# A change to a kernel

A Trainium2 kernel in raw Bass. Each change is traced through the code before it is run; then its result is given, and at the end why.

## The inputs

From the reference program:

~~~python
kernel_name = 'mk_decoder_postln_d1_seqx_r8_27a9ef'
~~~

The reference program's inputs, by name, type and shape:

~~~text
x: float32 [32, 128, 128]
ctx_1024: float32 [32, 128, 128]
L0_attn_W_in: float32 [512, 128]
L0_attn_conv_w: float32 [256, 1, 4]
L0_attn_conv_b: float32 [256]
L0_attn_W_x: float32 [96, 256]
L0_attn_W_dt: float32 [256, 64]
L0_attn_b_dt: float32 [256]
L0_attn_A_log: float32 [256, 16]
L0_attn_D_skip: float32 [256]
L0_attn_W_out: float32 [128, 256]
L0_xattn_W_Q: float32 [128, 128]
L0_xattn_W_K: float32 [128, 128]
L0_xattn_W_V: float32 [128, 128]
L0_xattn_W_O: float32 [128, 128]
L0_ffn_w_red: float32 [128, 16]
L0_ffn_wg: float32 [8, 16]
L0_ffn_w1: float32 [8, 128, 512]
L0_ffn_b1: float32 [8, 512]
L0_ffn_w2: float32 [8, 512, 128]
L0_ffn_b2: float32 [8, 128]
~~~

## The kernel

This version passes the check below. Parts that the changes do not touch are left out, as marked.

~~~python
from contextlib import ExitStack
import numpy as np
import concourse.bass as bass
from concourse import mybir
ALU = mybir.AluOpType
ACT = mybir.ActivationFunctionType
AX = mybir.AxisListType
F32 = mybir.dt.float32
BF16 = mybir.dt.bfloat16
I32 = mybir.dt.int32
U32 = mybir.dt.uint32
P = 128
NSEQ = 32
UB = 4
UN = NSEQ // UB
UT = UB * P
H, DH = 8, 16
HV = H // 2
EI, NST, RANK = 256, 16, 64
NE, FF = 8, 512
FC = FF // P
TOK = NSEQ * P
CAP = 2 * TOK
WROW = FF + FC
ROW = P + 2
NT = TOK // P + NE - 1
GT = 3
NG = NT // GT
QR = P // UB
EPS = 1e-5
def at_least(eng, sem, n):
    if isinstance(n, int) and n <= 0:
        return
    eng.wait_ge(sem, n)
class Chain:
    def __init__(self, eng, sem):
        self.eng, self.sem, self.done, self.n = eng, sem, 0, 0
    def __call__(self, ins):
        self.n += 1
        ins.then_inc(self.sem, 1)
        self.eng.wait_ge(self.sem, self.done + self.n)
    def enter(self, rounds, per_round):
        self.before, self.per_round = self.done + self.n, per_round
        self.done, self.n = self.before + rounds * per_round, 0
    def leave(self, rounds):
        assert self.n == self.per_round, f"a round has {self.n} steps"
        self.done, self.n = self.before + rounds * self.per_round, 0
def decoder_program(nc, x_t, x_tok, ctx_t, wz_t, wx_t, wdt_t, small, a_log, wout_t, wqkvo_t,
                    wred_t, wg, w1b, w2, b2, consts, out):
    ctx = ExitStack()
    with ctx:
        def sb(name, shape, dt=F32):
            return ctx.enter_context(nc.sbuf_tensor(name, shape, dt))
        def sem(name):
            return ctx.enter_context(nc.semaphore(name))
        lists = nc.dram_tensor("expert_lists", [(NE + 1) * CAP, ROW], F32, kind="Internal").ap()
        bias_parts = nc.dram_tensor("bias_parts", [3, NE * P], BF16, kind="Internal").ap()
        ps = ctx.enter_context(nc.psum_tensor("ps", [P, 8, 512], F32))
        W0, W1, W2, CT = ps[:, 4, :], ps[:, 5, :], ps[:, 6, :], ps[:, 7, :]
        wz = sb("wz", [P, EI]); wx = sb("wx", [P, 2, 96]); wdt = sb("wdt", [RANK, EI])
        sm = sb("sm", [P, 4])
        alog = sb("alog", [P, 2, NST]); wout = sb("wout", [P, 2, P])
        wqkvo = sb("wqkvo", [P, 4, P]); wred = sb("wred", [16, P]); wgs = sb("wgs", [NE, 16])
        w2s = sb("w2s", [P, NE * FC * P])
        CW = 2 * P + HV + 32 + 4 + UN + 39 * 8 + 4
        cst = sb("cst", [P, CW])
        o = 0
        ident = cst[:, o:o + P]; o += P
        before_f = cst[:, o:o + P]; o += P
        hmask = cst[:, o:o + HV]; o += HV
        rank = cst[:, o:o + UB * NE]; o += UB * NE
        ids = cst[:, o:o + UB]; o += UB
        base = cst[:, o:o + UN]; o += UN
        tnum = cst[0:1, o:o + NT * NE]; o += NT * NE
        ones_c = cst[:, o:o + 1]; o += 4
        ones_b = sb("ones_b", [P, P], BF16); before = sb("before", [P, P], BF16)
        ones3 = sb("ones3", [P, P], BF16)
        ones_f = sb("ones_f", [P, P])
        mh = sb("mh", [P, 4])
        dbc = sb("dbc", [P, 96]); dlt = sb("dlt", [RANK, 1])
        v = sb("v", [P, 14, 2]); dn = sb("dn", [P, 8, 2 * NST])
        yd = sb("yd", [P, 2, P]); wsum = sb("wsum", [P, 2, P])
        wr = sb("wr", [P, NE]); g8 = sb("g8", [NE, 20]); wgT = sb("wgT", [16, NE])
        xt = sb("xt", [P, 2, UT]); xk = sb("xk", [P, 2, UT]); ct_in = sb("ct_in", [P, 2, UT])
        zs = sb("zs", [P, 2, UT]); sg = sb("sg", [P, 2, UT]); g = sb("g", [P, 2, UT])
        xs = sb("xs", [P, UB, P]); st = sb("st", [P, UB, 6]); mv = sb("mv", [P, 4, UB])
# ... lines 87 to 91 left out
        VW = H * (2 * DH + DH)
# ... lines 93 to 95 left out
        re = sb("re", [P, 2, P]); ctT = sb("ctT", [P, UB, P])
        x2 = sb("x2", [P, 2, UB, ROW]); x2T = sb("x2T", [P, UB, P])
        df = sb("df", [P, UB, NE]); er = sb("er", [P, UB, NE]); rk = sb("rk", [P, UB, NE])
        r4 = sb("r4", [P, 6, UB]); oh = sb("oh", [P, UB, NE], BF16)
        seen = sb("seen", [P, 2, NE], BF16); cu = sb("cu", [P, NE]); pr = sb("pr", [P, UB, NE])
        idx = sb("idx", [P, 2, UB], U32)
        pad = sb("pad", [P, ROW]); tailx = sb("tailx", [QR, UB], U32)
        tb = sb("tb", [1, 12, NT]); cn = sb("cn", [P, 8, NE]); cni = sb("cni", [1, NE], I32)
        ge = sb("ge", [1, 2, NT * NE]); tab = sb("tab", [1, 2, NT], I32); pad_at = sb("pad_at", [1, NE], I32)
        BW = NE
        bf = sb("bf", [P, 3, BW]); bp = sb("bp", [P, 3, BW], BF16)
        bias = sb("bias", [P, NE * P], BF16)
        NX = 2 * GT
        xr = sb("xr", [P, NX, ROW]); w1t = sb("w1t", [P, NX, WROW]); xrT = sb("xrT", [P, GT, P])
        hp = sb("hp", [P, GT, FF]); hT = sb("hT", [P, GT, FF])
        rsd = sb("rsd", [P, NX, P]); ot = sb("ot", [P, NX, P])
        tix = sb("tix", [P, NX], U32)
        tnew = sb("tnew", [P, NX], U32)
        st3 = sb("st3", [P, NX, 6]); mv3 = sb("mv3", [P, 4, NX])
        ve3 = sb("ve3", [P, NX]); rs3 = sb("rs3", [P, NX]); nb3 = sb("nb3", [P, NX])
        S = {n: sem(n) for n in (
            "consts_in weights_in experts_in bias_in bias_out bias_back memset_done ones_done mix_rows mix_rows_copied "
            "delta_pre delta_raw exp_a exp_b ln_c dax yd_ready router_norm router_pow wg_turned wgT_ready "
            "router_mm "
            "z_ready z_copied z_scaled gate_ready g_ready mixed ln1_var ln1_rstd ln1_shift x1_ready x1_kept x1T_ready "
            "x1T_copied q_ready qbd_ready k_ready k_copied v_ready v_copied "
            "scores shifted exp_ready summed recip_ready attn_ready ctx_ready ctx_copied "
            "proj ln2_sum ln2_var ln2_rstd ln2_shift x2_ready x2T_ready x2T_copied logits diff_ready "
            "gate_exp onehot pos_ready idx_ready pads_out pad_ready counts table_ready "
            "dve act pool rowT rowT_copied hidden biased gelu y_ready res_ready var3 rstd3 "
            "shift3 out_ready ids_kept").split()}
        xt_in = [sem(f"xt_in{p}") for p in range(2)]
        xk_in = [sem(f"xk_in{p}") for p in range(2)]
        ct_in_s = [sem(f"ctx_in{p}") for p in range(2)]
        rows_out = [sem(f"rows_out{k}") for k in range(2 * UB)]
        rows_in = [sem(f"rows_in{k}") for k in range(NX)]
        w1_in = [sem(f"w1_in{k}") for k in range(NX)]
        final_out = [sem(f"final_out{k}") for k in range(NX)]
        def schedule(unit):
            for a in range(-2, UN + 2):
                unit(a)
        def mixer_out(u):
            return ps[:, 2, :] if u == 0 else W0
        def real(u):
            return 0 <= u < UN
        def schedule2(eng, group, chain=None, per_round=0):
            for n in range(5):
                group(n, n // 2, n % 2)
            with eng.Fori(2, NG // 2 - 1) as k:
                if chain:
                    chain.enter(k - 2, per_round)
                group(2 * k + 1, k, 1)
                group(2 * k + 2, k + 1, 0)
                if chain:
                    chain.leave(NG // 2 - 3)
            for n in range(NG - 2, NG + 2):
                group(n, n // 2, n % 2)
        block = ctx.enter_context(nc.Block())
        @block.sync
        def _(sp):
            def load(n):
                par, cols = n % 2, bass.ds(n * UT, UT)
                at_least(sp, S["z_ready"], 2 * (n - 1))
                sp.dma_start(xt[:, par, :], x_t[:, cols]).then_inc(xt_in[par], 16)
                at_least(sp, S["ln1_var"], n - 1)
                sp.dma_start(xk[:, par, :], x_tok[:, cols]).then_inc(xk_in[par], 16)
                at_least(sp, S["v_ready"], n - 1)
                sp.dma_start(ct_in[:, par, :], ctx_t[:, cols]).then_inc(ct_in_s[par], 16)
            sp.dma_start(wx[:, :, :], wx_t).then_inc(S["consts_in"], 16)
            sp.dma_start(wdt[:, :], wdt_t).then_inc(S["consts_in"], 16)
            sp.dma_start(sm[:, :], small).then_inc(S["consts_in"], 16)
            sp.dma_start(alog[:, :, :], a_log).then_inc(S["consts_in"], 16)
            sp.dma_start(cst[:, :], consts).then_inc(S["consts_in"], 16)
            sp.dma_start(wz[:, :], wz_t).then_inc(S["weights_in"], 16)
            load(0)
            sp.dma_start(wout[:, :, :], wout_t).then_inc(S["weights_in"], 16)
            sp.dma_start(wqkvo[:, :, :], wqkvo_t).then_inc(S["weights_in"], 16)
            sp.dma_start(wred[:, :], wred_t).then_inc(S["weights_in"], 16)
            sp.dma_start(wgs[:, :], wg).then_inc(S["weights_in"], 16)
            load(1)
            sp.dma_start(bf[:, 0, :], b2).then_inc(S["bias_in"], 16)
            sp.dma_start(w2s[:, :], w2).then_inc(S["experts_in"], 16)
            sp.wait_ge(S["bias_out"], 1)
            sp.dma_start(bias_parts.rearrange("k (p f) -> p k f", p=P), bp[:, :, :]).then_inc(S["bias_back"], 16)
            sp.wait_ge(S["bias_back"], 16)
            sp.wait_ge(S["memset_done"], 4)
            sp.dma_start(bias[0:3, :], bias_parts).then_inc(S["bias_back"], 16)
            for n in range(2, UN):
                load(n)
            sp.wait_ge(S["pad_ready"], 1)
            sp.wait_ge(S["counts"], 2)
            for e in range(NE // 2):
                at = sp.value_load(pad_at[0:1, e:e + 1], min_val=0, max_val=NE * CAP)
                sp.dma_start(lists[bass.ds(at, P), :], pad[:, :]).then_inc(S["pads_out"], 16)
            sp.wait_ge(S["table_ready"], 1)
            first = sp.value_load(tab[0:1, 0, 0:1], min_val=0, max_val=NE * CAP)
# ... lines 192 to 194 left out
            def group(n, k, par):
                if isinstance(n, int) and n >= NG:
                    return
                for s in range(GT):
# ... lines 199 to 204 left out
                    else:
                        at = sp.value_load(tab[0:1, 0, bass.ds(t, 1)], min_val=0, max_val=NE * CAP)
                    sp.dma_start(xr[:, slot, :], lists[bass.ds(at, P), :]).then_inc(rows_in[slot], 16)
                    row = at // CAP * P
                    sp.dma_start(w1t[:, slot, :], w1b[bass.ds(row, P), :]).then_inc(w1_in[slot], 16)
            group(0, 0, 0)
            group(1, 0, 1)
# ... lines 212 to 216 left out
        def _(pe):
            mm, tr = nc.tensor.matmul, nc.tensor.transpose
            pe.wait_ge(S["consts_in"], 80)
            pe.wait_ge(S["ones_done"], 1)
            for c in range(2):
                mm(W0[:, 0:96], ones_f[:, :], wx[:, c, :], start=(c == 0), stop=(c == 1))
            for c in range(2):
                last = mm(W1[0:RANK, 0:1], wx[:, c, 0:RANK], ones_f[:, 0:1], start=(c == 0), stop=(c == 1))
            last.then_inc(S["mix_rows"], 1)
            pe.wait_ge(S["mix_rows_copied"], 1)
            for c in range(2):
                last = mm(W2[:, c:c + 1], wdt[:, c * P:(c + 1) * P], dlt[:, :], start=True, stop=True)
            last.then_inc(S["delta_raw"], 1)
            def router():
                pe.wait_ge(S["router_norm"], 2)
                pe.wait_ge(S["weights_in"], 80)
                tr(CT[0:16, 0:NE], g8[:, 0:16], ident[0:NE, 0:NE]).then_inc(S["wg_turned"], 1)
                pe.wait_ge(S["wgT_ready"], 1)
                mm(CT[:, 16:16 + NE], wred[:, :], wgT[:, :], start=True, stop=True).then_inc(S["router_mm"], 1)
            def front(u):
                if real(u):
                    par = u % 2
                    at_least(pe, S["ln1_var"], u)
                    at_least(pe, S["x2T_copied"], u - 3)
                    mm(W0, wz[:, 0:P], xt[:, par, :], start=True, stop=True).then_inc(S["z_ready"], 1)
            def back(u):
                if real(u):
                    par = u % 2
                    pe.wait_ge(xt_in[par], (u // 2 + 1) * 16)
                    if u == 0:
                        pe.wait_ge(S["weights_in"], 80)
                    at_least(pe, S["z_copied"], 2 * u)
                    at_least(pe, S["v_copied"], u - 1)
                    mm(W1, wz[:, P:2 * P], xt[:, par, :], start=True, stop=True).then_inc(S["z_ready"], 1)
            def mix(u):
                if real(u):
                    pe.wait_ge(S["g_ready"], u + 1)
                    for b in range(UB):
                        for c in range(2):
                            last = mm(mixer_out(u)[:, b * P:(b + 1) * P], g[:, c, b * P:(b + 1) * P], wout[:, c, :],
                                      start=(c == 0), stop=(c == 1))
                    last.then_inc(S["mixed"], 1)
            def turn_x1(u):
                if real(u):
                    pe.wait_ge(S["x1_ready"], u + 1)
                    pe.wait_ge(S["z_copied"], 2 * min(u + 2, UN))
                    for b in range(UB):
                        last = tr(W1[:, b * P:(b + 1) * P], x1[:, b, :], ident)
                    last.then_inc(S["x1T_ready"], 1)
            def keys(u):
                if real(u):
                    pe.wait_ge(S["x1T_copied"], u + 1)
                    pe.wait_ge(ct_in_s[u % 2], (u // 2 + 1) * 16)
                    mm(W1, wqkvo[:, 1, :], ct_in[:, u % 2, :], start=True, stop=True).then_inc(S["k_ready"], 1)
            def queries(u):
                if real(u):
                    pe.wait_ge(S["x1T_copied"], u + 1)
                    at_least(pe, S["ln2_sum"], u - 1)
                    if u == 0:
                        pe.wait_ge(S["router_mm"], 1)
                    mm(W2, wqkvo[:, 0, :], x1T[:, :], start=True, stop=True).then_inc(S["q_ready"], 1)
            def values(u):
                if real(u):
                    pe.wait_ge(S["k_copied"], u + 1)
                    for b in range(UB):
                        last = mm(W1[:, b * P:(b + 1) * P], ct_in[:, u % 2, b * P:(b + 1) * P],
                                  wqkvo[:, 2, :], start=True, stop=True)
                    last.then_inc(S["v_ready"], 1)
# ... lines 285 to 298 left out
            def head_sum(u, j):
                if real(u):
                    pe.wait_ge(S["exp_ready"], UB * u + j + 1)
                    for h in range(H):
                        last = mm(ps[:, 2 * (j % 2), 0:P], ident, E[:, j, h, :], start=(h == 0), stop=(h == H - 1))
                    last.then_inc(S["summed"], 1)
# ... lines 305 to 326 left out
            def turn_x2(u):
                if real(u):
                    pe.wait_ge(S["x2_ready"], u + 1)
                    pe.wait_ge(S["ln1_var"], min(u + 4, UN))
                    for t in range(UB):
                        last = tr(W0[:, t * P:(t + 1) * P], x2[:, u % 2, t, 0:P], ident)
                    last.then_inc(S["x2T_ready"], 1)
            def route_logits(u):
                if real(u):
                    pe.wait_ge(S["x2T_copied"], u + 1)
                    pe.wait_ge(S["qbd_ready"], min(u + 3, UN))
                    pe.wait_ge(S["ln2_sum"], u + 1)
                    for t in range(UB):
                        last = mm(W2[:, t * NE:(t + 1) * NE], x2T[:, t, :], wr[:, :], start=True, stop=True)
                    last.then_inc(S["logits"], 1)
# ... lines 342 to 377 left out
                head_sum(a, 0)
                positions(a - 2)
                project(a - 1)
            schedule(unit)
            pe.wait_ge(S["idx_ready"], UN)
            mm(W0[:, 0:NE], ones_b[:, :], seen[:, 1, :], start=True, stop=True).then_inc(S["counts"], 1)
            XT = ps[:, 0, 0:P]
            pe.wait_ge(S["table_ready"], 1)
            pe.wait_ge(S["experts_in"], 16)
            pe.wait_ge(S["bias_back"], 32)
            def turn_rows(t, k, slot):
                pe.wait_ge(rows_in[slot], 16 * (k + 1))
                at_least(pe, S["rowT_copied"], t)
                tr(XT, xr[:, slot, 0:P], ident).then_inc(S["rowT"], 1)
            turn_rows(0, 0, 0)
            def group(n, k, par):
                whole = isinstance(n, int)
                for s in range(GT):
                    t = n * GT + s
                    if not whole or t < NT:
                        slot = par * GT + s
                        pe.wait_ge(w1_in[slot], 16 * (k + 1))
                        if not whole or t >= GT:
                            at_least(pe, S["biased"], t - GT + 1)
                        pe.wait_ge(S["rowT_copied"], t + 1)
                        for c in range(FC):
                            last = mm(ps[:, 1 + s, c * P:(c + 1) * P], w1t[:, slot, c * P:(c + 1) * P],
                                      xrT[:, s, :], start=True, stop=True)
                        last.then_inc(S["hidden"], 1)
                    if not whole or t + 1 < NT:
                        if s < 2:
                            turn_rows(t + 1, k, par * GT + s + 1)
                        else:
                            turn_rows(t + 1, k if par == 0 else k + 1, (1 - par) * GT)
                    if not whole or (2 <= t < NT + 2):
                        sc = (s - 2) % GT
                        e = pe.value_load(tab[0:1, 1, bass.ds(t - 2, 1)], min_val=0, max_val=NE - 1)
                        Y = ps[:, 4 + (par * GT + s) % 2, 0:P]
                        if not whole or t > 3:
                            at_least(pe, S["res_ready"], t - 3)
                        mm(Y, ones3[:, :], bias[:, bass.ds(e * P, P)], start=True, stop=False)
                        pe.wait_ge(S["gelu"], t - 1)
                        for c in range(FC):
                            last = mm(Y, hT[:, sc, c * P:(c + 1) * P], w2s[:, bass.ds(e * FF + c * P, P)],
                                      start=False, stop=(c == FC - 1))
                        last.then_inc(S["y_ready"], 1)
            schedule2(pe, group)
        @block.scalar
        def _(act):
            A = nc.scalar.activation
            link = Chain(act, S["act"])
            act.wait_ge(S["consts_in"], 80)
            link(A(dn[:, 0, :], alog[:, :, :].rearrange("p c n -> p (c n)"), ACT.Exp))
            act.wait_ge(S["delta_pre"], 1)
# ... lines 432 to 436 left out
            def exps(u, j):
                if real(u):
                    act.wait_ge(S["shifted"], UB * u + j + 1)
                    A(E[:, j, :, :], E[:, j, :, :], ACT.Exp).then_inc(S["exp_ready"], 1)
            def z_copy(u):
                if real(u):
                    act.wait_ge(S["z_ready"], 2 * u + 2)
                    at_least(act, S["g_ready"], u)
                    if u < 2:
                        A(sg[:, :, :], ps[:, 4:6, :], ACT.Tanh, scale=0.5).then_inc(S["gate_ready"], 1)
                    else:
                        A(zs[:, :, :], ps[:, 4:6, :], ACT.Identity).then_inc(S["z_copied"], 1)
            def z_tanh(u):
                if real(u) and u >= 2:
                    A(sg[:, :, :], ps[:, 4:6, :], ACT.Tanh, scale=0.5).then_inc(S["z_copied"], 1)
            def gate(u):
                if real(u) and u >= 2:
                    act.wait_ge(S["z_copied"], 2 * u + 2)
                    A(sg[:, :, :], sg[:, :, :], ACT.Identity, bias=ones_c).then_inc(S["gate_ready"], 1)
            def normed_x1(u):
                if real(u):
                    act.wait_ge(S["ln1_shift"], u + 1)
                    at_least(act, S["x1T_ready"], u)
                    at_least(act, S["x1_kept"], u)
                    for b in range(UB):
                        last = A(x1[:, b, :], xs[:, b, :], ACT.Identity, bias=nb[:, b:b + 1], scale=rs[:, b:b + 1])
                    last.then_inc(S["x1_ready"], 1)
            def copy_x1T(u):
                if real(u):
                    act.wait_ge(S["x1T_ready"], u + 1)
                    at_least(act, S["q_ready"], u)
                    A(x1T[:, :], W1, ACT.Identity).then_inc(S["x1T_copied"], 1)
            def head_queries(u):
                if real(u):
                    act.wait_ge(S["q_ready"], u + 1)
                    at_least(act, S["scores"], UB * (u - 1))
                    for v_ in range(HV):
                        last = A(qbd[:, u % 2, v_, :, :], W2, ACT.Identity, scale=hmask[:, v_:v_ + 1])
                    last.then_inc(S["qbd_ready"], 1)
            def copy_keys(u):
                if real(u):
                    act.wait_ge(S["k_ready"], u + 1)
                    at_least(act, S["scores"], UB * u)
                    A(kt[:, :, :], W1, ACT.Identity).then_inc(S["k_copied"], 1)
            def copy_values(u):
                if real(u):
                    act.wait_ge(S["v_ready"], u + 1)
                    at_least(act, S["ctx_ready"], UB * (u - 1))
                    if u < 2:
                        act.wait_ge(S["memset_done"], 5)
                    A(vbd[:, u % 2, :, :].rearrange("p b (h w) -> p b h w", w=3 * DH)[:, :, :, 0:DH],
                      W1, ACT.Identity).then_inc(S["v_copied"], 1)
            def copy_context(u):
                if real(u):
                    act.wait_ge(S["ctx_ready"], UB * (u + 1))
                    at_least(act, S["proj"], u)
                    A(ctT[:, :, :], CT, ACT.Identity).then_inc(S["ctx_copied"], 1)
            def normed_x2(u):
                if real(u):
# ... lines 496 to 504 left out
            def copy_x2T(u):
                if real(u):
                    act.wait_ge(S["x2T_ready"], u + 1)
                    at_least(act, S["logits"], u)
                    A(x2T[:, :, :], W0, ACT.Identity).then_inc(S["x2T_copied"], 1)
            def route_exp(u):
                if real(u):
                    act.wait_ge(S["diff_ready"], u + 1)
                    A(er[:, :, :], df[:, :, :], ACT.Exp).then_inc(S["gate_exp"], 1)
# ... lines 514 to 532 left out
            for e in range(NE // 2, NE):
                at = act.value_load(pad_at[0:1, e:e + 1], min_val=0, max_val=NE * CAP)
                act.dma_start(lists[bass.ds(at, P), :], pad[:, :]).then_inc(S["pads_out"], 16)
            def copy_rows(t, n, s, slot):
                act.wait_ge(S["rowT"], t + 1)
                if not isinstance(t, int) or t >= GT:
                    at_least(act, S["hidden"], t - GT + 1)
                if not isinstance(t, int) or t >= NX:
                    at_least(act, S["ids_kept"], n - 1)
                A(tnew[:, slot:slot + 1], xr[:, slot, P + 1:ROW], ACT.Identity)
                A(xrT[:, s, :], ps[:, 0, 0:P], ACT.Identity).then_inc(S["rowT_copied"], 1)
            copy_rows(0, 0, 0, 0)
            def group(n, k, par):
# ... lines 546 to 564 left out
        def _(dve):
            V = nc.vector
# ... lines 567 to 575 left out
            V.tensor_copy(pad[:, P:P + 1], pad[:, 0:1]).then_inc(S["pad_ready"], 1)
            dve.wait_ge(S["consts_in"], 80)
            link(V.tensor_copy(before[:, :], before_f))
            dve.wait_ge(S["mix_rows"], 1)
            V.tensor_copy(dbc[:, :], W0[:, 0:96])
            V.tensor_copy(dlt[:, :], W1[0:RANK, 0:1]).then_inc(S["mix_rows_copied"], 1)
            dve.wait_ge(S["delta_raw"], 1)
            link(V.tensor_tensor(v[:, 0, :], W2[:, 0:2], sm[:, 0:2], ALU.add))
            link(V.tensor_scalar(v[:, 1, :], v[:, 0, :], -1.0, None, ALU.mult))
            V.tensor_tensor(v[:, 2, :], v[:, 0, :], v[:, 1, :], ALU.min).then_inc(S["delta_pre"], 1)
            dve.wait_ge(S["exp_a"], 1)
            V.tensor_scalar(v[:, 4, :], v[:, 3, :], 1.0, None, ALU.add).then_inc(S["exp_b"], 1)
            dve.wait_ge(S["weights_in"], 80)
            link(V.tensor_tensor(g8[:, 0:16], wgs[:, :], wgs[:, :], ALU.mult))
            V.tensor_reduce(g8[:, 16:17], g8[:, 0:16], AX.X, ALU.add).then_inc(S["router_norm"], 1)
            dve.wait_ge(S["ln_c"], 1)
            dve.wait_ge(S["exp_b"], 1)
# ... lines 593 to 603 left out
            link(V.tensor_tensor(dn3[:, 1], dn3[:, 0], delta, ALU.mult))
            V.tensor_scalar(dn[:, 2, :], dn[:, 1, :], -1.0, None, ALU.mult).then_inc(S["dax"], 1)
            link(V.tensor_tensor(dn[:, 4, 0:NST], dbc[:, RANK:RANK + NST], dbc[:, RANK + NST:96], ALU.mult))
            pw3 = pw[:, :, :].rearrange("p (c n) t -> p c n t", c=2)
# ... lines 608 to 624 left out
            def router():
                dve.wait_ge(S["router_pow"], 1)
                link(V.tensor_scalar(g8[:, 18:19], g8[:, 17:18], 1e-4, None, ALU.max))
                link(V.reciprocal(g8[:, 18:19], g8[:, 18:19]))
                V.tensor_scalar(g8[:, 0:16], wgs[:, :], g8[:, 18:19], None, ALU.mult).then_inc(S["router_norm"], 1)
                dve.wait_ge(S["wg_turned"], 1)
                V.tensor_copy(wgT[:, :], CT[0:16, 0:NE]).then_inc(S["wgT_ready"], 1)
                dve.wait_ge(S["router_mm"], 1)
                link(V.tensor_copy(wr[:, :], CT[:, 16:16 + NE]))
                dve.wait_ge(S["bias_in"], 16)
                for n in range(3):
                    link(V.tensor_copy(bp[:, n, :], bf[:, n, :]))
                    if n < 2:
                        link(V.tensor_tensor(bf[:, n + 1, :], bf[:, n, :], bp[:, n, :], ALU.subtract))
                V.tensor_copy(pr[:, 0, :], wr[:, :]).then_inc(S["bias_out"], 1)
            def variance(st, mv, ve, done):
                V.tensor_tensor(mv[:, 1], st[:, :, 1], st[:, :, 4], ALU.subtract)
                link(V.scalar_tensor_tensor(mv[:, 2], st[:, :, 2], P * EPS, st[:, :, 5], ALU.add, ALU.add))
                V.scalar_tensor_tensor(mv[:, 0], mv[:, 1], 0.5, st[:, :, 1], ALU.mult, ALU.subtract)
                link(V.scalar_tensor_tensor(mv[:, 3], mv[:, 1], 0.25, mv[:, 1], ALU.mult, ALU.mult))
                V.scalar_tensor_tensor(ve, mv[:, 2], 1.0 / P, mv[:, 3], ALU.mult, ALU.add).then_inc(done, 1)
            def layer_norm(xs, st, mv, ve, done):
                for b in range(UB):
                    last = V.bn_stats(st[:, b, :], xs[:, b, :])
                link(last)
                variance(st, mv, ve[:, :], done)
            lg = W2[:, 0:UB * NE].rearrange("p (t e) -> p t e", t=UB)
            pos = ps[:, 3, 0:UB * NE].rearrange("p (t e) -> p t e", t=UB)
            def maximum(u, j):
                if real(u):
                    dve.wait_ge(S["scores"], UB * u + j + 1)
                    pp = 2 * (j % 2)
                    link(V.tensor_reduce(mx[:, j % 2, :], ps[:, pp:pp + 2, :].rearrange("p g (h q) -> p q (g h)", h=4),
                                         AX.X, ALU.max))
            def shift(u, j):
                if real(u):
                    pp = 2 * (j % 2)
                    at_least(dve, S["ctx_ready"], UB * u + j - 3)
                    V.tensor_tensor(E[:, j, :, :], ps[:, pp:pp + 2, :].rearrange("p g (h q) -> p (g h) q", h=4),
                                    mx[:, j % 2, :].unsqueeze(1).to_broadcast([P, H, P]),
                                    ALU.subtract).then_inc(S["shifted"], 1)
            def inverse(u, j):
                if real(u):
                    i = UB * u + j
                    dve.wait_ge(S["summed"], i + 1)
                    at_least(dve, S["attn_ready"], i - 1)
                    V.reciprocal(re[:, j % 2, :], ps[:, 2 * (j % 2), 0:P]).then_inc(S["recip_ready"], 1)
            def last_weights():
                jj = UB - 1
                dve.wait_ge(S["recip_ready"], UB * UN)
                V.tensor_tensor(E[:, jj, :, :], E[:, jj, :, :],
                                re[:, jj % 2, :].unsqueeze(1).to_broadcast([P, H, P]), ALU.mult)
                dve.wait_ge(S["attn_ready"], UB * UN - 1)
                V.tensor_copy(mx[0:1, 0, 0:1], re[0:1, jj % 2, 0:1]).then_inc(S["attn_ready"], 1)
            def early_gate(u):
                dve.wait_ge(S["gate_ready"], u + 1)
                V.scalar_tensor_tensor(zs[:, :, :], sg[:, :, :], 1.0, ps[:, 4:6, :], ALU.add,
                                       ALU.mult).then_inc(S["z_copied"], 2)
            def ln1(u):
                if real(u):
                    dve.wait_ge(S["mixed"], u + 1)
                    dve.wait_ge(xk_in[u % 2], 16 * (u // 2 + 1))
                    at_least(dve, S["x1_ready"], u)
                    link(V.tensor_tensor(xs[:, :, :], mixer_out(u).rearrange("p (b d) -> p b d", b=UB),
                                         xk[:, u % 2, :].rearrange("p (b d) -> p b d", b=UB), ALU.add))
                    layer_norm(xs, st, mv, ve, S["ln1_var"])
            def keep_x1(u):
                if real(u):
                    dve.wait_ge(S["x1_ready"], u + 1)
                    V.tensor_copy(x1r[:, u % 2, :, :], x1[:, :, :]).then_inc(S["x1_kept"], 1)
            def ln2(u):
                if real(u):
# ... lines 697 to 699 left out
                    V.tensor_tensor(xs2[:, :, :], W2.rearrange("p (b d) -> p b d", b=UB),
                                    x1r[:, u % 2, :, :], ALU.add).then_inc(S["ln2_sum"], 1)
                    dve.wait_ge(S["ln2_sum"], u + 1)
                    layer_norm(xs2, st2, mv2, ve2, S["ln2_var"])
            def best_logit(u):
                if real(u):
                    dve.wait_ge(S["logits"], u + 1)
                    link(V.tensor_reduce(r4[:, 0, :], lg, AX.X, ALU.max))
                    V.tensor_tensor(df[:, :, :], lg, r4[:, 0, :].unsqueeze(2).to_broadcast([P, UB, NE]),
                                    ALU.subtract).then_inc(S["diff_ready"], 1)
# ... lines 710 to 720 left out
            def own_positions(u):
                if real(u):
                    dve.wait_ge(S["pos_ready"], u + 1)
                    link(V.tensor_tensor(pr[:, :, :], pos, oh[:, :, :], ALU.mult))
            def places(u):
                if real(u):
# ... lines 727 to 735 left out
                    V.tensor_scalar(idx[:, par, :], r4[:, 3, :], float(NE * CAP), None,
                                    ALU.add).then_inc(S["idx_ready"], 1)
            def unit(a):
                if a < 0:
# ... lines 740 to 766 left out
            link(V.tensor_scalar(cn[0:1, 1, :], rank[0:1, 0:NE], float(-CAP), float(NE * CAP), ALU.mult, ALU.add))
            V.tensor_tensor(pad_at[:, :], cn[0:1, 1, :], cn[0:1, 0, :], ALU.add).then_inc(S["counts"], 1)
            link(V.tensor_scalar(cn[0:1, 3, :], cn[0:1, 0, :], float(P - 1), 1.0 / P, ALU.add, ALU.mult))
            link(V.tensor_scalar(cni[:, :], cn[0:1, 3, :], 1.0 / 256 - 0.5, None, ALU.add))
# ... lines 771 to 782 left out
            link(V.tensor_scalar(tab[:, 0, :], tb[:, 4, :], float(NE * CAP), None, ALU.min))
            V.tensor_scalar(tab[:, 1, :], tb[:, 0, :], float(NE - 1), None, ALU.min).then_inc(S["table_ready"], 1)
            def group(n, k, par):
                whole = isinstance(n, int)
                for s in range(GT):
                    t = n * GT + s
                    if s == 0 and (not whole or n >= 2):
                        dve.wait_ge(S["rstd3"], n - 1)
                        lo, hi = par * GT, par * GT + GT
                        V.tensor_tensor(nb3[:, lo:hi], mv3[:, 0, lo:hi], rs3[:, lo:hi],
                                        ALU.mult).then_inc(S["shift3"], 1)
                    if not whole or t < NT:
                        slot = par * GT + s
                        dve.wait_ge(S["hidden"], t + 1)
                        if not whole or t >= GT:
                            at_least(dve, S["gelu"], t - GT + 1)
                        V.tensor_tensor(hp[:, s, :].rearrange("p (c q) -> p c q", c=FC),
                                        ps[:, 1 + s, :].rearrange("p (c q) -> p c q", c=FC),
                                        w1t[:, slot, FF:WROW].unsqueeze(2).to_broadcast([P, FC, P]),
                                        ALU.add).then_inc(S["biased"], 1)
                    if not whole or 2 <= t < NT + 2:
                        slot = (par * GT + s - 2) % NX
                        dve.wait_ge(S["y_ready"], t - 1)
                        if not whole or t - 2 >= NX:
                            at_least(dve, S["out_ready"], t - 2 - NX + 1)
                        V.scalar_tensor_tensor(rsd[:, slot, :], ps[:, 4 + slot % 2, 0:P], xr[:, slot, P:P + 1],
                                               xr[:, slot, 0:P], ALU.mult, ALU.add).then_inc(S["res_ready"], 1)
                        dve.wait_ge(S["res_ready"], t - 1)
                        link(V.bn_stats(st3[:, slot, :], rsd[:, slot, :]))
                    if s == 1 and (not whole or 1 <= n <= NG):
                        lo = (1 - par) * GT
                        variance(st3[:, lo:lo + GT, :], mv3[:, :, lo:lo + GT], ve3[:, lo:lo + GT], S["var3"])
                        if not whole or n >= 3:
                            for slot in range(lo, lo + GT):
                                dve.wait_ge(final_out[slot], 16 * (k if par == 1 else k - 1))
                        V.tensor_copy(tix[:, lo:lo + GT], tnew[:, lo:lo + GT]).then_inc(S["ids_kept"], 1)
            schedule2(dve, group, link, VECTOR_STEPS_2)
        @block.gpsimd
        def _(pool):
            G = nc.gpsimd
            G.memset(ones3[:, :], 0.0).then_inc(S["memset_done"], 1)
            pool.wait_ge(S["memset_done"], 1)
            G.memset(ones3[0:3, :], 1.0).then_inc(S["memset_done"], 1)
            G.iota(tailx[:, :], pattern=[[QR, UB]], base=NE * CAP, channel_multiplier=1).then_inc(S["memset_done"], 1)
            G.memset(bias[:, :], 0.0).then_inc(S["memset_done"], 1)
            G.memset(vbd[:, 0, :, :], 0.0)
            pool.wait_ge(S["router_norm"], 1)
            G.tensor_tensor(g8[:, 17:18], g8[:, 16:17], g8[:, 19:20], ALU.pow).then_inc(S["router_pow"], 1)
            G.memset(vbd[:, 1, :, :], 0.0).then_inc(S["memset_done"], 1)
            pool.wait_ge(S["pad_ready"], 1)
            pool.wait_ge(S["memset_done"], 5)
            for t in range(UB):
                G.indirect_dma_start(out=lists, out_offset=bass.IndirectOffsetOnAxis(ap=tailx[:, t:t + 1], axis=0),
                                     in_=pad[0:QR, :], in_offset=None).then_inc(rows_out[UB + t], 16)
            def normalize(u, j):
                if real(u) and (u, j) != (UN - 1, UB - 1):
                    pool.wait_ge(S["recip_ready"], UB * u + j + 1)
                    G.tensor_tensor(E[:, j, :, :], E[:, j, :, :],
                                    re[:, j % 2, :].unsqueeze(1).to_broadcast([P, H, P]),
                                    ALU.mult).then_inc(S["attn_ready"], 1)
            def scale_z(u):
                if real(u):
                    pool.wait_ge(S["z_copied"], 2 * u + 1 if u >= 2 else 2 * u + 2)
                    if u == 0:
                        pool.wait_ge(S["yd_ready"], 1)
                    scaled = g if u < 2 else zs
                    if u < 2:
# ... lines 850 to 855 left out
            def gate(u):
                if real(u) and u >= 2:
                    pool.wait_ge(S["z_scaled"], u - 1)
                    pool.wait_ge(S["gate_ready"], u + 1)
                    at_least(pool, S["mixed"], u)
                    G.tensor_tensor(g[:, :, :], zs[:, :, :], sg[:, :, :], ALU.mult).then_inc(S["g_ready"], 1)
            def ln1_power(u):
                if real(u):
                    pool.wait_ge(S["ln1_var"], u + 1)
                    at_least(pool, S["x1_ready"], u)
                    G.tensor_tensor(rs[:, :], ve[:, :], mh[:, :], ALU.pow).then_inc(S["ln1_rstd"], 1)
                    pool.wait_ge(S["ln1_rstd"], u + 1)
                    G.tensor_tensor(nb[:, :], mv[:, 0], rs[:, :], ALU.mult).then_inc(S["ln1_shift"], 1)
            def ln2_power(u):
                if real(u):
                    pool.wait_ge(S["ln2_var"], u + 1)
                    at_least(pool, S["x2_ready"], u)
                    G.tensor_tensor(rs2[:, :], ve2[:, :], mh[:, :], ALU.pow).then_inc(S["ln2_rstd"], 1)
                    pool.wait_ge(S["ln2_rstd"], u + 1)
                    G.tensor_tensor(nb2[:, :], mv2[:, 0], rs2[:, :], ALU.mult).then_inc(S["ln2_shift"], 1)
            def scatter(u):
                if real(u):
                    pool.wait_ge(S["idx_ready"], u + 1)
                    for t in range(UB):
                        G.indirect_dma_start(
                            out=lists, out_offset=bass.IndirectOffsetOnAxis(ap=idx[:, u % 2, t:t + 1], axis=0),
                            in_=x2[:, u % 2, t, :], in_offset=None).then_inc(rows_out[u % 2 * UB + t], 16)
            def unit(a):
                scale_z(a + 2)
# ... lines 885 to 893 left out
            def group(n, k, par):
                whole = isinstance(n, int)
                def power():
                    if not whole or 1 <= n <= NG:
                        lo = (1 - par) * GT
                        pool.wait_ge(S["var3"], n)
                        if not whole:
                            pool.wait_ge(S["out_ready"], (n - 1) * GT)
                        G.tensor_tensor(rs3[:, lo:lo + GT], ve3[:, lo:lo + GT], mh[:, 0:GT],
                                        ALU.pow).then_inc(S["rstd3"], 1)
                if not whole or n < NG:
                    power()
                if not whole or 2 <= n:
                    if whole:
                        pool.wait_ge(S["out_ready"], (n - 1) * GT)
                    for s in range(GT):
                        slot = par * GT + s
                        G.indirect_dma_start(
                            out=out, out_offset=bass.IndirectOffsetOnAxis(ap=tix[:, slot:slot + 1], axis=0),
                            in_=ot[:, slot, :], in_offset=None, bounds_check=TOK - 1,
                            oob_is_err=False).then_inc(final_out[slot], 16)
                if whole and n >= NG:
                    power()
            schedule2(pool, group)
            for slot in range(NX):
                pool.wait_ge(final_out[slot], 16 * ((NG + (slot < GT)) // 2))
            for n, q in enumerate(rows_out):
                pool.wait_ge(q, 16 * (UN // 2 + n // UB))
            pool.wait_ge(S["pads_out"], 16 * NE)
            pool.wait_ge(S["bias_back"], 32)
VECTOR_STEPS_2 = 10
def constants():
    f = np.float32
    p = np.arange(P)
    hmask = (p[:, None] // DH % HV == np.arange(HV)[None, :]).astype(f) * f(DH ** -0.5)
    rank = np.tile(NE - np.arange(NE), UB)[None, :].repeat(P, 0).astype(f)
    ids = (p[:, None] + P * np.arange(UB)[None, :]).astype(f)
    base = np.tile(UT * np.arange(UN), (P, 1)).astype(f)
    tnum = np.repeat(np.arange(NT), NE)[None, :].repeat(P, 0).astype(f)
    before = (p[:, None] < p[None, :]).astype(f)
    rest = np.zeros((P, 4), f)
    rest[:, 0], rest[:, 1] = 1.0, -0.5
    return np.ascontiguousarray(np.concatenate(
        [np.eye(P, dtype=f), before, hmask, rank, ids, base, tnum, rest], 1))
def kernel(x, ctx_1024, L0_attn_W_in, L0_attn_conv_w, L0_attn_conv_b, L0_attn_W_x, L0_attn_W_dt,
           L0_attn_b_dt, L0_attn_A_log, L0_attn_D_skip, L0_attn_W_out, L0_xattn_W_Q, L0_xattn_W_K,
           L0_xattn_W_V, L0_xattn_W_O, L0_ffn_w_red, L0_ffn_wg, L0_ffn_w1, L0_ffn_b1, L0_ffn_w2, L0_ffn_b2):
    import concourse.bacc as bacc
    from concourse.bass_utils import run_bass_kernel_spmd
    def c(a):
        return np.ascontiguousarray(a)
    x, ctx_1024 = np.asarray(x), np.asarray(ctx_1024)
    chunks = lambda a: c(np.asarray(a).reshape(2, P, -1).transpose(1, 0, 2))
    t = lambda a: np.asarray(a).T
    w1, w2, b1 = np.asarray(L0_ffn_w1), np.asarray(L0_ffn_w2), np.asarray(L0_ffn_b1)
    ins = {
        "x_t": c(x.transpose(2, 0, 1).reshape(P, TOK)),
        "x_tok": c(x.transpose(1, 0, 2).reshape(P, TOK)),
        "ctx_t": c(ctx_1024.transpose(2, 0, 1).reshape(P, TOK)),
        "wz_t": c(t(L0_attn_W_in)[:, EI:]),
        "wx_t": chunks(t(L0_attn_W_x)),
        "wdt_t": c(t(L0_attn_W_dt)),
        "small": c(np.concatenate([np.asarray(L0_attn_b_dt).reshape(2, P).T,
                                   np.asarray(L0_attn_D_skip).reshape(2, P).T], 1)),
        "a_log": chunks(L0_attn_A_log),
        "wout_t": chunks(t(L0_attn_W_out)),
        "wqkvo_t": c(np.stack([t(L0_xattn_W_Q), t(L0_xattn_W_K), t(L0_xattn_W_V), t(L0_xattn_W_O)], 1)),
        "wred_t": c(t(L0_ffn_w_red)),
        "wg": c(np.asarray(L0_ffn_wg)),
        "w1b": c(np.concatenate([np.concatenate([w1, b1.reshape(NE, FC, P).transpose(0, 2, 1)], 2).reshape(NE * P, WROW),
                                 np.zeros((P, WROW), np.float32)], 0)),
        "w2": c(w2.reshape(NE, FC, P, P).transpose(2, 0, 1, 3).reshape(P, NE * FC * P)),
        "b2": c(np.asarray(L0_ffn_b2).reshape(P, NE)),
        "consts": constants(),
    }
    nc = bacc.Bacc("TRN2", target_bir_lowering=False, num_devices=1)
    args = [nc.dram_tensor("in_" + n, a.shape, mybir.dt.from_np(a.dtype), kind="ExternalInput").ap()
            for n, a in ins.items()]
    out = nc.dram_tensor("out", [TOK, P], F32, kind="ExternalOutput").ap()
    decoder_program(nc, *args, out)
    r = run_bass_kernel_spmd(nc, [{"in_" + n: a for n, a in ins.items()}], core_ids=[0])
    return r.results[0]["out"].reshape(NSEQ, P, P)
~~~

## The check

Each version is built for the chip and then run in the instruction-level simulator with its race detector on. The run must end, and the outputs must be finite and agree with the reference within bounds. A version can fail by a data race, a semaphore race, a deadlock, NaN or inf, wrong values, a read of memory that it has not written, or a refusal by the build. The simulator fills memory that was never written with NaN and refuses most reads of bytes that still belong to an earlier tile.

## Change 1, to the kernel above

~~~diff
--- before.py
+++ after.py
@@ -21,7 +21,7 @@
 FC = FF // P
 TOK = NSEQ * P
 CAP = 2 * TOK
-WROW = FF + FC
+WROW = FF + FC + P
 ROW = P + 2
 NT = TOK // P + NE - 1
 GT = 3
@@ -46,7 +46,7 @@
         assert self.n == self.per_round, f"a round has {self.n} steps"
         self.done, self.n = self.before + rounds * self.per_round, 0
 def decoder_program(nc, x_t, x_tok, ctx_t, wz_t, wx_t, wdt_t, small, a_log, wout_t, wqkvo_t,
-                    wred_t, wg, w1b, w2, b2, consts, out):
+                    wred_t, wg, w1b, w2, consts, out):
     ctx = ExitStack()
     with ctx:
         def sb(name, shape, dt=F32):
@@ -54,7 +54,6 @@
         def sem(name):
             return ctx.enter_context(nc.semaphore(name))
         lists = nc.dram_tensor("expert_lists", [(NE + 1) * CAP, ROW], F32, kind="Internal").ap()
-        bias_parts = nc.dram_tensor("bias_parts", [3, NE * P], BF16, kind="Internal").ap()
         ps = ctx.enter_context(nc.psum_tensor("ps", [P, 8, 512], F32))
         W0, W1, W2, CT = ps[:, 4, :], ps[:, 5, :], ps[:, 6, :], ps[:, 7, :]
         wz = sb("wz", [P, EI]); wx = sb("wx", [P, 2, 96]); wdt = sb("wdt", [RANK, EI])
@@ -74,7 +73,6 @@
         tnum = cst[0:1, o:o + NT * NE]; o += NT * NE
         ones_c = cst[:, o:o + 1]; o += 4
         ones_b = sb("ones_b", [P, P], BF16); before = sb("before", [P, P], BF16)
-        ones3 = sb("ones3", [P, P], BF16)
         ones_f = sb("ones_f", [P, P])
         mh = sb("mh", [P, 4])
         dbc = sb("dbc", [P, 96]); dlt = sb("dlt", [RANK, 1])
@@ -102,19 +100,17 @@
         pad = sb("pad", [P, ROW]); tailx = sb("tailx", [QR, UB], U32)
         tb = sb("tb", [1, 12, NT]); cn = sb("cn", [P, 8, NE]); cni = sb("cni", [1, NE], I32)
         ge = sb("ge", [1, 2, NT * NE]); tab = sb("tab", [1, 2, NT], I32); pad_at = sb("pad_at", [1, NE], I32)
-        BW = NE
-        bf = sb("bf", [P, 3, BW]); bp = sb("bp", [P, 3, BW], BF16)
-        bias = sb("bias", [P, NE * P], BF16)
         NX = 2 * GT
         xr = sb("xr", [P, NX, ROW]); w1t = sb("w1t", [P, NX, WROW]); xrT = sb("xrT", [P, GT, P])
         hp = sb("hp", [P, GT, FF]); hT = sb("hT", [P, GT, FF])
+        xb = sb("xb", [P, GT, P])
         rsd = sb("rsd", [P, NX, P]); ot = sb("ot", [P, NX, P])
         tix = sb("tix", [P, NX], U32)
         tnew = sb("tnew", [P, NX], U32)
         st3 = sb("st3", [P, NX, 6]); mv3 = sb("mv3", [P, 4, NX])
         ve3 = sb("ve3", [P, NX]); rs3 = sb("rs3", [P, NX]); nb3 = sb("nb3", [P, NX])
         S = {n: sem(n) for n in (
-            "consts_in weights_in experts_in bias_in bias_out bias_back memset_done ones_done mix_rows mix_rows_copied "
+            "consts_in weights_in experts_in memset_done ones_done mix_rows mix_rows_copied "
             "delta_pre delta_raw exp_a exp_b ln_c dax yd_ready router_norm router_pow wg_turned wgT_ready "
             "router_mm "
             "z_ready z_copied z_scaled gate_ready g_ready mixed ln1_var ln1_rstd ln1_shift x1_ready x1_kept x1T_ready "
@@ -122,7 +118,7 @@
             "scores shifted exp_ready summed recip_ready attn_ready ctx_ready ctx_copied "
             "proj ln2_sum ln2_var ln2_rstd ln2_shift x2_ready x2T_ready x2T_copied logits diff_ready "
             "gate_exp onehot pos_ready idx_ready pads_out pad_ready counts table_ready "
-            "dve act pool rowT rowT_copied hidden biased gelu y_ready res_ready var3 rstd3 "
+            "dve act pool rowT rowT_copied hidden biased with_bias gelu y_ready res_ready var3 rstd3 "
             "shift3 out_ready ids_kept").split()}
         xt_in = [sem(f"xt_in{p}") for p in range(2)]
         xk_in = [sem(f"xk_in{p}") for p in range(2)]
@@ -173,13 +169,7 @@
             sp.dma_start(wred[:, :], wred_t).then_inc(S["weights_in"], 16)
             sp.dma_start(wgs[:, :], wg).then_inc(S["weights_in"], 16)
             load(1)
-            sp.dma_start(bf[:, 0, :], b2).then_inc(S["bias_in"], 16)
             sp.dma_start(w2s[:, :], w2).then_inc(S["experts_in"], 16)
-            sp.wait_ge(S["bias_out"], 1)
-            sp.dma_start(bias_parts.rearrange("k (p f) -> p k f", p=P), bp[:, :, :]).then_inc(S["bias_back"], 16)
-            sp.wait_ge(S["bias_back"], 16)
-            sp.wait_ge(S["memset_done"], 4)
-            sp.dma_start(bias[0:3, :], bias_parts).then_inc(S["bias_back"], 16)
             for n in range(2, UN):
                 load(n)
             sp.wait_ge(S["pad_ready"], 1)
@@ -384,7 +374,6 @@
             XT = ps[:, 0, 0:P]
             pe.wait_ge(S["table_ready"], 1)
             pe.wait_ge(S["experts_in"], 16)
-            pe.wait_ge(S["bias_back"], 32)
             def turn_rows(t, k, slot):
                 pe.wait_ge(rows_in[slot], 16 * (k + 1))
                 at_least(pe, S["rowT_copied"], t)
@@ -415,11 +404,10 @@
                         Y = ps[:, 4 + (par * GT + s) % 2, 0:P]
                         if not whole or t > 3:
                             at_least(pe, S["res_ready"], t - 3)
-                        mm(Y, ones3[:, :], bias[:, bass.ds(e * P, P)], start=True, stop=False)
                         pe.wait_ge(S["gelu"], t - 1)
                         for c in range(FC):
                             last = mm(Y, hT[:, sc, c * P:(c + 1) * P], w2s[:, bass.ds(e * FF + c * P, P)],
-                                      start=False, stop=(c == FC - 1))
+                                      start=(c == 0), stop=(c == FC - 1))
                         last.then_inc(S["y_ready"], 1)
             schedule2(pe, group)
         @block.scalar
@@ -483,7 +471,7 @@
                     act.wait_ge(S["v_ready"], u + 1)
                     at_least(act, S["ctx_ready"], UB * (u - 1))
                     if u < 2:
-                        act.wait_ge(S["memset_done"], 5)
+                        act.wait_ge(S["memset_done"], 2)
                     A(vbd[:, u % 2, :, :].rearrange("p b (h w) -> p b h w", w=3 * DH)[:, :, :, 0:DH],
                       W1, ACT.Identity).then_inc(S["v_copied"], 1)
             def copy_context(u):
@@ -631,12 +619,6 @@
                 V.tensor_copy(wgT[:, :], CT[0:16, 0:NE]).then_inc(S["wgT_ready"], 1)
                 dve.wait_ge(S["router_mm"], 1)
                 link(V.tensor_copy(wr[:, :], CT[:, 16:16 + NE]))
-                dve.wait_ge(S["bias_in"], 16)
-                for n in range(3):
-                    link(V.tensor_copy(bp[:, n, :], bf[:, n, :]))
-                    if n < 2:
-                        link(V.tensor_tensor(bf[:, n + 1, :], bf[:, n, :], bp[:, n, :], ALU.subtract))
-                V.tensor_copy(pr[:, 0, :], wr[:, :]).then_inc(S["bias_out"], 1)
             def variance(st, mv, ve, done):
                 V.tensor_tensor(mv[:, 1], st[:, :, 1], st[:, :, 4], ALU.subtract)
                 link(V.scalar_tensor_tensor(mv[:, 2], st[:, :, 2], P * EPS, st[:, :, 5], ALU.add, ALU.add))
@@ -798,15 +780,19 @@
                             at_least(dve, S["gelu"], t - GT + 1)
                         V.tensor_tensor(hp[:, s, :].rearrange("p (c q) -> p c q", c=FC),
                                         ps[:, 1 + s, :].rearrange("p (c q) -> p c q", c=FC),
-                                        w1t[:, slot, FF:WROW].unsqueeze(2).to_broadcast([P, FC, P]),
+                                        w1t[:, slot, FF:FF + FC].unsqueeze(2).to_broadcast([P, FC, P]),
                                         ALU.add).then_inc(S["biased"], 1)
+                        V.scalar_tensor_tensor(xb[:, s, :], w1t[:, slot, FF + FC:WROW], xr[:, slot, P:P + 1],
+                                               xr[:, slot, 0:P], ALU.mult, ALU.add).then_inc(S["with_bias"], 1)
                     if not whole or 2 <= t < NT + 2:
                         slot = (par * GT + s - 2) % NX
                         dve.wait_ge(S["y_ready"], t - 1)
+                        dve.wait_ge(S["with_bias"], t - 1)
                         if not whole or t - 2 >= NX:
                             at_least(dve, S["out_ready"], t - 2 - NX + 1)
                         V.scalar_tensor_tensor(rsd[:, slot, :], ps[:, 4 + slot % 2, 0:P], xr[:, slot, P:P + 1],
-                                               xr[:, slot, 0:P], ALU.mult, ALU.add).then_inc(S["res_ready"], 1)
+                                               xb[:, (s - 2) % GT, :], ALU.mult,
+                                               ALU.add).then_inc(S["res_ready"], 1)
                         dve.wait_ge(S["res_ready"], t - 1)
                         link(V.bn_stats(st3[:, slot, :], rsd[:, slot, :]))
                     if s == 1 and (not whole or 1 <= n <= NG):
@@ -820,17 +806,13 @@
         @block.gpsimd
         def _(pool):
             G = nc.gpsimd
-            G.memset(ones3[:, :], 0.0).then_inc(S["memset_done"], 1)
-            pool.wait_ge(S["memset_done"], 1)
-            G.memset(ones3[0:3, :], 1.0).then_inc(S["memset_done"], 1)
             G.iota(tailx[:, :], pattern=[[QR, UB]], base=NE * CAP, channel_multiplier=1).then_inc(S["memset_done"], 1)
-            G.memset(bias[:, :], 0.0).then_inc(S["memset_done"], 1)
             G.memset(vbd[:, 0, :, :], 0.0)
             pool.wait_ge(S["router_norm"], 1)
             G.tensor_tensor(g8[:, 17:18], g8[:, 16:17], g8[:, 19:20], ALU.pow).then_inc(S["router_pow"], 1)
             G.memset(vbd[:, 1, :, :], 0.0).then_inc(S["memset_done"], 1)
             pool.wait_ge(S["pad_ready"], 1)
-            pool.wait_ge(S["memset_done"], 5)
+            pool.wait_ge(S["memset_done"], 2)
             for t in range(UB):
                 G.indirect_dma_start(out=lists, out_offset=bass.IndirectOffsetOnAxis(ap=tailx[:, t:t + 1], axis=0),
                                      in_=pad[0:QR, :], in_offset=None).then_inc(rows_out[UB + t], 16)
@@ -920,7 +902,6 @@
             for n, q in enumerate(rows_out):
                 pool.wait_ge(q, 16 * (UN // 2 + n // UB))
             pool.wait_ge(S["pads_out"], 16 * NE)
-            pool.wait_ge(S["bias_back"], 32)
 VECTOR_STEPS_2 = 10
 def constants():
     f = np.float32
@@ -945,7 +926,7 @@
     x, ctx_1024 = np.asarray(x), np.asarray(ctx_1024)
     chunks = lambda a: c(np.asarray(a).reshape(2, P, -1).transpose(1, 0, 2))
     t = lambda a: np.asarray(a).T
-    w1, w2, b1 = np.asarray(L0_ffn_w1), np.asarray(L0_ffn_w2), np.asarray(L0_ffn_b1)
+    w1, w2, b1, b2 = (np.asarray(a) for a in (L0_ffn_w1, L0_ffn_w2, L0_ffn_b1, L0_ffn_b2))
     ins = {
         "x_t": c(x.transpose(2, 0, 1).reshape(P, TOK)),
         "x_tok": c(x.transpose(1, 0, 2).reshape(P, TOK)),
@@ -960,10 +941,10 @@
         "wqkvo_t": c(np.stack([t(L0_xattn_W_Q), t(L0_xattn_W_K), t(L0_xattn_W_V), t(L0_xattn_W_O)], 1)),
         "wred_t": c(t(L0_ffn_w_red)),
         "wg": c(np.asarray(L0_ffn_wg)),
-        "w1b": c(np.concatenate([np.concatenate([w1, b1.reshape(NE, FC, P).transpose(0, 2, 1)], 2).reshape(NE * P, WROW),
+        "w1b": c(np.concatenate([np.concatenate([w1, b1.reshape(NE, FC, P).transpose(0, 2, 1),
+                                                 np.repeat(b2[:, None, :], P, 1)], 2).reshape(NE * P, WROW),
                                  np.zeros((P, WROW), np.float32)], 0)),
         "w2": c(w2.reshape(NE, FC, P, P).transpose(2, 0, 1, 3).reshape(P, NE * FC * P)),
-        "b2": c(np.asarray(L0_ffn_b2).reshape(P, NE)),
         "consts": constants(),
     }
     nc = bacc.Bacc("TRN2", target_bir_lowering=False, num_devices=1)
~~~

### Trace

1. The diff, hunk by hunk.
   - `WROW` goes from 516 to 644. `w1t` and the DRAM tensor `w1b` widen.
   - Parameter `b2`, DRAM `bias_parts`, and SBUF `ones3`, `bf`, `bp`, `bias` go; `xb` [128, 3, 128] F32 arrives.
   - Semaphores `bias_in`, `bias_out`, `bias_back` go; `with_bias` arrives.
   - SP loses the b2 load, the two bias DMAs and their waits.
   - PE loses its `bias_back` wait and the bias matmul into `Y` (banks 4 and 5). `start` becomes `(c == 0)`.
   - ACT `copy_values` waits for `memset_done` 2 instead of 5.
   - DVE `router` loses the split of b2 and the write of `pr`.
   - DVE `group` bounds the b1 slice, adds an `xb` write, adds a `with_bias` wait and takes `xb` as the addend.
   - Pool loses three memsets; its wait becomes 2. The final `bias_back` wait goes.
   - The host packs b2 into `w1b`.

2. Do the host shapes fit? `w1` is [8,128,512], b1 becomes [8,128,4], and `np.repeat(b2[:, None, :], P, 1)` is [8,128,128]. Axis 2 sums to 644, equal to `WROW`. The reshape gives 1024 rows, and the zero block adds 128. The greatest `row` is 8*128 = 1024, and `bass.ds(1024, 128)` ends at 1152, the tensor's end. The order of `ins` is now ... `wg`, `w1b`, `w2`, `consts`, matching the signature.

3. Is the arithmetic kept? Before: (b2 + h·w2)·gate + x. Now `xb` = b2·gate + x, then rsd = (h·w2)·gate + `xb`. Row e*128+p of `w1b` holds b2[e, :] for every p, so partition p, a token, sees the whole bias row along the free axis. The column range FF+FC = 516 to 644 has 128 elements, as `xr[:, slot, 0:P]` and `xb[:, s, :]` have. For dummy tiles `at` = NE*CAP selects the zero block, so b2 becomes 0 instead of the last expert's. Which rows such tiles deliver depends on their ids and `bounds_check=TOK - 1`; real tokens lie in tiles with `at` below NE*CAP and get their own expert's row.

4. Does the b1 add still read the right columns? `w1t[:, slot, FF:FF + FC]` has 4 columns and broadcasts to [P, 4, 128]. Left at `FF:WROW` it would have been 132 wide; the diff changed it.

5. Matmul group. With the bias matmul gone, does anything clear the bits? c=0 now has `start=True`, c=1..3 accumulate. The Trainium skill's PSUM page says a first matmul with that flag clears the bank's bits and overwrites, which suits `Y` alone in its bank. `Y` for t uses bank 4 + (par*3+s)%2. At t=4, the wait `res_ready` 1 means tile 0's bank was read before tile 2's result lands in it. That wait stands before the first matmul still. At t=2 and 3, banks 4 and 5 were last used by counts and earlier phases; `table_ready` 1 is waited on before the loop, after DVE's chained table work.

6. Who writes the sources of `xb` before DVE reads them? At t=0, DVE has passed `hidden` 1. PE raised that after `w1_in[0]` 16 and `rowT_copied` 1; ACT raised the latter after `rowT` 1, which follows PE's `rows_in[0]` 16. So both DMAs have landed, transitively. Middle trip, n=5, s=1, t=16, slot 4: `hidden` 17 follows `w1_in[4]` 16*(2+1) = 48, the third load of slot 4. Last, t=38, n=12, par 0, slot 2: `hidden` 39 follows `w1_in[2]` 16*7 = 112. All are full DMA counts.

7. Is `xb` read after write on DVE? The Trainium skill's Vector page warns that queue order does not make a same-engine read after write safe. At t=2 the code waits `with_bias` 1, tile 0's write. At t=16 it waits 15, tile 14's. At t=40 it waits 39, and 39 writes occur for t=0..38. The counter never falls short; only DVE increments it. Index: tile 14 was written at 14%3 = 2; at t=16, s=1, `(s - 2) % GT` = 2. At t=37, s=1, tile 35 gives 2 as well. At t=39, s=0, tile 37 gives 1. All agree.

8. Is `xb` overwritten too soon? `xb[0]` is read at t=2 for tile 0 and rewritten at t=3. At t=2, after the read, DVE waits `res_ready` 1, which is that read's completion. At t=3 the write follows. At t=17 slot 2 is rewritten after t=16 waited for `res_ready` 15. Closed by `dve.wait_ge(S["res_ready"], t - 1)`.

9. Can SP reload `w1t` while the new read runs? SP's waits (lines 199 to 204) are left out. The printed order is `xr` load first, then `w1t` of the same slot on the same issuing queue. The residual instruction reads `xr[:, slot, P:P+1]`, so the `xr` reload has to follow `res_ready` of that tile or something after it. Before that instruction DVE waits `with_bias` for the same tile, so the `w1t` reload inherits the order. The exact wait is unseen, though the `xr` read it must cover is later than the new `w1t` read.

10. Fori bookkeeping. `VECTOR_STEPS_2` is 10: three `bn_stats` links and two in `variance`, times two groups. The new instruction increments `with_bias` through `then_inc`, not `link`, so the count remains 10 and the assert in `leave` holds. NG is 13, the loop covers k=2..4, groups 5 to 10, then 11 to 14. Before it, groups 0 to 4 made 15 increments; at n=5, s=0, t=15 the wait is 14. The numbering is by absolute t, so it carries over.

11. Pool counts. `memset_done` now gets 1 from the iota and 1 from the `vbd[:, 1]` memset: 2 in all. ACT and Pool wait for 2, so both are required. The `vbd[:, 0]` memset has no increment, but it sits before the second memset on the same engine and both share each core's partitions; each core reaches the second after finishing its share of the first. `tailx` is complete at 2. No partial count is waited on.

12. What did the removed waits also order? SP once stalled on `bias_out`; now `load(2)` waits for `z_ready` 2, `ln1_var` 1 and `v_ready` 1, all independent of SP work past `load(1)`. `weights_in` still gets five loads, 80. PE's dropped `bias_back` guarded only `bias`. In `router`, `wr` is written under `link`, and DVE waits for it before any later work; PE's route matmul waits `ln2_sum` u+1, raised later by DVE. `pr` is written by `own_positions` before its use.

13. Operands. The new instruction has two F32 SBUF inputs, both starting at partition 0, one [P,1] scalar and an SBUF output: legal on VectorE, no quadrant mismatch. The residual has one PSUM input and SBUF `xb`. The new instruction touches no bank. Does `ones3` or `bias` survive in a printed line? None does.

14. Space. `w1t` grows 3072 bytes, `xb` adds 1536; removed are 256 + 96 + 48 + 2048 = 2448. Net +2160 bytes per partition. The total cannot be formed with allocation lines left out, and the growth is small.

15. Forecast. No fault was found on the printed lines. The riskiest new access is DVE's read of `w1t[:, slot, FF + FC:WROW]` against the slot's reload; it is closed by `dve.wait_ge(S["with_bias"], t - 1)` ahead of the residual, after which alone `xr` may be reloaded. The version should pass.

Verdict before the run: it passes the check (chance of passing: 90 in 100).

### Result

The version passed the check. It also gave the right result on a Trainium2 chip.

## Why change 1 passed

A near version deadlocked:

~~~text
DeadlockException: Deadlock detected!
simulate(): machine quiescent with 50 timeline(s) still parked — deadlock:
  core 0 I-3213: parked on SemWait { wait: SyncWait { sync_type: semaphore, id: 103, ant_name: Some("memset_done"), wait_mode: sem_ge_imm, wait_value: Some(5), wait_reg: None }, receive_overhead_ns: 8 }
  core 0 I-4124: parked on SemWait { wait: SyncWait { sync_type: semaphore, id: 141, ant_name: Some("summed"), wait_mode: sem_ge_imm, wait_value: Some(1), wait_reg: None }, receive_overhead_ns: 7 }
[cut]
~~~

From that version to this one:

~~~diff
--- before.py
+++ after.py
@@ -472,5 +472,5 @@
                     at_least(act, S["ctx_ready"], UB * (u - 1))
                     if u < 2:
-                        act.wait_ge(S["memset_done"], 5)
+                        act.wait_ge(S["memset_done"], 2)
                     A(vbd[:, u % 2, :, :].rearrange("p b (h w) -> p b h w", w=3 * DH)[:, :, :, 0:DH],
                       W1, ACT.Identity).then_inc(S["v_copied"], 1)
~~~

The easiest place to break is the count on `memset_done`. Before the change Pool raised it five times: two `ones3` memsets, the iota, the `bias` memset and the `vbd[:, 1, :, :]` memset. Three of these go, so the total is 2. A semaphore wait that exceeds every increment ever made never passes; that rule follows from the code. ACT's `act.wait_ge(S["memset_done"], 2)` in `copy_values` now asks for exactly that total, as does Pool's own wait.

The near version differs only in that line and kept 5. Its message shows I-3213 parked on `memset_done` with wait value 5; likely this is `copy_values(0)`, the only printed wait that still asked for 5. With ACT's queue stopped, `exp_ready` likely stays short, PE's `head_sum` never raises `summed`, and I-4124 stays parked on `summed` 1.

At 2 the wait still guards the data: the last increment is on the `vbd[:, 1, :, :]` memset, and the `vbd[:, 0, :, :]` memset precedes it on the same cores.

The new buffer `xb` holds by two waits: `dve.wait_ge(S["with_bias"], t - 1)` before the read and `dve.wait_ge(S["res_ready"], t - 1)` before the slot is rewritten.

The trace in hindsight. The forecast was right. Step 11 decided it: two increments remain, both waits ask for 2. Steps 7, 8 and 10 closed `xb` and the unchanged step count of 10; their numbers recount correctly.

Step 12 is false in "guarded only `bias`": SP sent the second `bias_back` DMA after `memset_done` 4, so that wait also ordered the PE read of `ones3`. Both buffers went, so nothing is left unguarded.

Steps 9 and 15 rest on SP's left-out waits before the `xr` reload, and step 5 partly on left-out table lines. The pass settles for the simulator the open doubts about the `w1t` reload, the dummy tiles and the space. On the chip only a right result is shown.

To carry over. When a change deletes instructions that increment a shared semaphore, recount its total and compare every remaining wait on it, on every engine. Then check that the lowered wait still covers the writes it guarded.
